# Two residual graph layers with layer norm over a sparse adjacency

A Trainium2 kernel in Tile, and a series of changes to it. Each change is traced through the code, then its result is given.

The kernel first reads `adj` in chunks of 128 rows; VectorE records in `mk` which 64-column windows of each row hold a nonzero, and rank matmuls with `max` and `match_replace` turn this into lists of up to 512 row numbers per window. The first layer is computed densely for six row chunks; its other ten chunks and both Chebyshev hops multiply only the listed rows and the diagonal block. `gather_r` fetches the listed pieces of the adjacency by GpSimd indirect DMA into the `stage` buffers, and `keep_r` multiplies them by `has` into `rc` and `rct`; `listed_rows` gathers the feature rows into the buffers of `Y` and accumulates in PSUM. Waits are generated from the accesses to each buffer, and tiles of one tag share the pool's slots. If the lists miss a row, `over` selects a dense path that recomputes both layers from `y0_d`.

## The reference

~~~python
import numpy as np
import jax
import jax.numpy as jnp
def _softmax(x, axis=-1):
    return jax.nn.softmax(x, axis=axis)
def _gelu(x):
    return jax.nn.gelu(x, approximate=True)
def _silu(x):
    return jax.nn.silu(x)
def _sigmoid(x):
    return jax.nn.sigmoid(x)
def _layernorm(x, axis=-1, eps=1e-5):
    m = jnp.mean(x, axis=axis, keepdims=True)
    v = jnp.var(x, axis=axis, keepdims=True)
    return (x - m) / jnp.sqrt(v + eps)
def _scatter_add(tgt, idx, src, axis=0):
    return tgt.at[idx].add(src)
def _segment_sum(src, seg, n):
    return jax.ops.segment_sum(src, seg, n)
kernel_name = 'mk_adj_resnorm_d2_adj_128_c1771d'
def setup_inputs(seed: int = 0):
    np.random.seed(seed)
    _w = jnp.asarray
    def _rec_inputs():
        import jax
        import jax.numpy as jnp
        _gk = jax.random.key(seed)
        x = -0.0005207 + 1.001 * jax.random.normal(jax.random.fold_in(_gk, 1), (8, 2048, 128), jnp.float32)
        _a = jax.random.bernoulli(jax.random.fold_in(_gk, 2), 0.00195312, (2048, 2048))
        _a = jnp.logical_or(_a, jnp.swapaxes(_a, -1, -2))
        _a = jnp.logical_or(_a, jnp.eye(2048, dtype=bool))
        _af = _a.astype(jnp.float32)
        _af = _af * jax.random.uniform(jax.random.fold_in(_gk, 3), (2048, 2048), jnp.float32, 0.05, 5.22011)
        adj = _af
        return x, adj
    x, adj = _rec_inputs()
    def _L0_gnn_setup():
        import jax, jax.numpy as jnp
        import numpy as np
        B, N, D, OUT = (8, 2048, 128, 128)
        key = jax.random.key(seed)
        k1, k2, k3, k4, k5, k6 = jax.random.split(key, 6)
        stdv = 1.0 / np.sqrt(OUT)
        inputs = jax.random.normal(k1, (B, N, D), dtype=jnp.float32)
        relation = jax.random.normal(k2, (N, N), dtype=jnp.float32)
        gl = 1.0 / np.sqrt(2 * D + 1)
        g_w = jax.random.uniform(k3, (2 * D + 1,), minval=-gl, maxval=gl, dtype=jnp.float32)
        g_b = jax.random.uniform(k4, (), minval=-gl, maxval=gl, dtype=jnp.float32)
        weight = jax.random.uniform(k5, (D, OUT), minval=-stdv, maxval=stdv, dtype=jnp.float32)
        bias = jax.random.uniform(k6, (OUT,), minval=-stdv, maxval=stdv, dtype=jnp.float32)
        return {'inputs': inputs, 'relation': relation, 'g_w': g_w, 'g_b': g_b, 'weight': weight, 'bias': bias}
    _L0_gnn_all = _L0_gnn_setup()
    _L0_gnn_in = {k: v for k, v in _L0_gnn_all.items() if k in ('g_w', 'g_b', 'weight', 'bias', )}
    del _L0_gnn_all
    def _L1_gnn_setup():
        import jax, jax.numpy as jnp
        import numpy as np
        B, N, F_IN, F_OUT, ORDERS = (32, 2048, 128, 128, 2)
        NUM_MATRICES = 2 * ORDERS + 1
        def _cheb_hops(x0, A, orders):
            hops = []
            x1 = jnp.einsum('bnf,nw->bwf', x0, A)
            hops.append(x1)
            xk_1, xk_2 = (x1, x0)
            for _ in range(2, orders + 1):
                x2 = 2.0 * jnp.einsum('bnf,nw->bwf', xk_1, A) - xk_2
                hops.append(x2)
                xk_1, xk_2 = (x2, xk_1)
            return hops
        key = jax.random.key(seed)
        k1, k2, k3, k4, k5 = jax.random.split(key, 5)
        X = jax.random.normal(k1, (B, N, F_IN), dtype=jnp.float32)
        A1 = jax.random.uniform(k2, (N, N), dtype=jnp.float32) * (2.0 / N)
        A2 = jax.random.uniform(k3, (N, N), dtype=jnp.float32) * (2.0 / N)
        stdv = 1.0 / np.sqrt(F_OUT)
        Theta1 = jax.random.uniform(k4, (F_IN * NUM_MATRICES, F_OUT), dtype=jnp.float32, minval=-stdv, maxval=stdv)
        bias = jax.random.uniform(k5, (F_OUT,), dtype=jnp.float32, minval=-stdv, maxval=stdv)
        return {'X': X, 'A1': A1, 'A2': A2, 'Theta1': Theta1, 'bias': bias}
    _L1_gnn_all = _L1_gnn_setup()
    _L1_gnn_in = {k: v for k, v in _L1_gnn_all.items() if k in ('Theta1', 'bias', )}
    del _L1_gnn_all
    return {
        "x": x,
        "adj": adj,
        "L0_gnn_g_w": _L0_gnn_in["g_w"],
        "L0_gnn_g_b": _L0_gnn_in["g_b"],
        "L0_gnn_weight": _L0_gnn_in["weight"],
        "L0_gnn_bias": _L0_gnn_in["bias"],
        "L1_gnn_Theta1": _L1_gnn_in["Theta1"],
        "L1_gnn_bias": _L1_gnn_in["bias"],
    }
def reference(x, adj, L0_gnn_g_w, L0_gnn_g_b, L0_gnn_weight, L0_gnn_bias, L1_gnn_Theta1, L1_gnn_bias):
    import jax
    import jax.numpy as jnp
    def _L0_gnn_ref(inputs, relation, g_w, g_b, weight, bias):
        import jax, jax.numpy as jnp
        import numpy as np
        B, N, D, OUT = (8, 2048, 128, 128)
        b, n, d = inputs.shape
        w_j = g_w[:d]
        w_i = g_w[d:2 * d]
        w_r = g_w[2 * d]
        sj = inputs @ w_j
        si = inputs @ w_i
        res = si[:, :, None] + sj[:, None, :] + relation[None] * w_r + g_b
        agg = jnp.einsum('bij,bjd->bid', res, inputs)
        return agg @ weight + bias
    def _L1_gnn_ref(X, A1, A2, Theta1, bias):
        import jax, jax.numpy as jnp
        import numpy as np
        B, N, F_IN, F_OUT, ORDERS = (32, 2048, 128, 128, 2)
        NUM_MATRICES = 2 * ORDERS + 1
        def _cheb_hops(x0, A, orders):
            hops = []
            x1 = jnp.einsum('bnf,nw->bwf', x0, A)
            hops.append(x1)
            xk_1, xk_2 = (x1, x0)
            for _ in range(2, orders + 1):
                x2 = 2.0 * jnp.einsum('bnf,nw->bwf', xk_1, A) - xk_2
                hops.append(x2)
                xk_1, xk_2 = (x2, xk_1)
            return hops
        xs = [X] + _cheb_hops(X, A1, ORDERS) + _cheb_hops(X, A2, ORDERS)
        x = jnp.stack(xs, axis=2)
        b, n = (X.shape[0], X.shape[1])
        x = x.reshape(b, n, -1)
        out = jax.nn.relu(x @ Theta1 + bias)
        return out
    x = _layernorm(x + _L0_gnn_ref(x, adj, L0_gnn_g_w, L0_gnn_g_b, L0_gnn_weight, L0_gnn_bias), axis=-1)
    x = _layernorm(x + _L1_gnn_ref(x, adj, adj, L1_gnn_Theta1, L1_gnn_bias), axis=-1)
    return x
~~~

## The kernel

This version passes the check below.

~~~python
from contextlib import ExitStack
import concourse.bass as bass
import concourse.tile as tile
from concourse import mybir
from concourse.masks import make_identity
from concourse._compat import with_exitstack
F32 = mybir.dt.float32
I32 = mybir.dt.int32
AF = mybir.ActivationFunctionType
ALU = mybir.AluOpType
AX = mybir.AxisListType
EPS = 1e-5
@with_exitstack
def kernel_body(
    ctx: ExitStack,
    tc: tile.TileContext,
    x: bass.AP,
    adj: bass.AP,
    g_w: bass.AP,
    g_b: bass.AP,
    weight: bass.AP,
    bias0: bass.AP,
    theta: bass.AP,
    bias1: bass.AP,
    out: bass.AP,
):
    nc = tc.nc
    P = 128
    B, N, D = x.shape
    NC = N // P
    NG = NC // 4
    HB = B // 2
    BD = B * D
    TW = 64
    NW = N // TW
    KL = 4
    ND = 6
    PAD = 40000
    assert D == P and B == 8 and NW == 32
    y0_d = nc.dram_tensor("y0_d", (N, BD), F32).ap()
    rr_d = nc.dram_tensor("rr_d", (NC - ND, N, 2, P), F32).ap()
    u_d = nc.dram_tensor("u_d", (N, BD), F32).ap()
    y_d = nc.dram_tensor("y_d", (N, BD), F32).ap()
    xt_d = nc.dram_tensor("xt_d", (ND, P, BD), F32).ap()
    x1_d = nc.dram_tensor("x1_d", (N, BD), F32).ap()
    const = ctx.enter_context(tc.tile_pool(name="const", bufs=1))
    keep = ctx.enter_context(tc.tile_pool(name="keep", bufs=1))
    ypool = ctx.enter_context(tc.tile_pool(name="ypool", bufs=1))
    w4 = ctx.enter_context(tc.tile_pool(name="w4", bufs=5))
    w8 = ctx.enter_context(tc.tile_pool(name="w8", bufs=4))
    trp = ctx.enter_context(tc.tile_pool(name="trp", bufs=3))
    small = ctx.enter_context(tc.tile_pool(name="small", bufs=2))
    p_acc = ctx.enter_context(tc.tile_pool(name="p_acc", bufs=1, space=bass.MemoryType.PSUM))
    p_tr = ctx.enter_context(tc.tile_pool(name="p_tr", bufs=2, space=bass.MemoryType.PSUM))
    p_sm = ctx.enter_context(tc.tile_pool(name="p_sm", bufs=2, space=bass.MemoryType.PSUM))
    rc = keep.tile([P, NW, KL, TW], F32, name="rc")
    rct = keep.tile([P, NW - 2 * ND, KL, TW], F32, name="rct")
    idx = keep.tile([P, KL * NW], I32, name="idx")
    idr = keep.tile([P, KL * NW], I32, name="idr")
    idt = keep.tile([P, KL * NW], I32, name="idt")
    has = keep.tile([P, KL * NW], F32, name="has")
    over = keep.tile([1, 1], I32, name="over")
    Y = [ypool.tile([P, B, D], F32, name=f"Y{c}", tag=f"Y{c}") for c in range(NC)]
    stage = [keep.tile([P, 2 * KL * P], F32, name=f"stage{n}") for n in range(3)]
    bank = [p_acc.tile([P, HB, D], F32, name=f"acc{n}", tag=f"acc{n}") for n in range(4)]
    def rows4(name):
        return w4.tile([P, B, D], F32, name=name, tag="w4")
    def rows8(name, shape):
        return w8.tile(shape, F32, name=name, tag="w8")
    def flat(t):
        return t.rearrange("p b f -> p (b f)")
    ident = const.tile([P, P], F32)
    make_identity(nc, ident)
    w_sb = const.tile([P, D], F32)
    nc.scalar.dma_start(out=w_sb, in_=weight)
    wr = const.tile([P, 1], F32)
    nc.scalar.dma_start(out=wr, in_=g_w[2 * D:2 * D + 1][None, :].to_broadcast([P, 1]))
    gb = const.tile([P, 1], F32)
    nc.scalar.dma_start(out=gb, in_=g_b[None, :].to_broadcast([P, 1]))
    wx = const.tile([P, D + 2], F32)
    with nc.allow_non_contiguous_dma(reason="two columns of 128 numbers"):
        nc.scalar.dma_start(out=wx[:, D:D + 2], in_=g_w[0:2 * D].rearrange("(t p) -> p t", p=P))
    b0row = const.tile([1, D], F32)
    nc.scalar.dma_start(out=b0row, in_=bias0[None, :])
    b1bc = const.tile([P, 1, D], F32)
    nc.scalar.dma_start(out=b1bc[:, 0, :], in_=bias1[None, :].to_broadcast([P, D]))
    th = const.tile([P, 5, D], F32)
    nc.scalar.dma_start(out=th, in_=theta.rearrange("(m p) f -> p m f", p=P))
    nc.vector.tensor_scalar(wx[:, 0:D], w_sb, wr, None, op0=ALU.mult)
    nc.vector.tensor_add(th[:, 4, :], th[:, 2, :], th[:, 4, :])
    nc.vector.tensor_sub(th[:, 2, :], th[:, 0, :], th[:, 4, :])
    nc.vector.tensor_add(th[:, 0, :], th[:, 4, :], th[:, 4, :])
    nc.vector.tensor_add(th[:, 1, :], th[:, 1, :], th[:, 3, :])
    epst = const.tile([P, 1], F32)
    nc.vector.memset(epst, EPS)
    e8 = const.tile([1, B + 1], F32)
    nc.vector.memset(e8, 0.0)
    nc.vector.memset(e8[:, B:B + 1], 1.0)
    ones = const.tile([P, P], F32)
    nc.vector.memset(ones, 1.0)
    zero = const.tile([P, NW], F32)
    nc.vector.memset(zero, 0.0)
    sel = const.tile([P, 32], F32)
    nc.vector.tensor_add(sel, ident[:, 0:32], ident[:, 32:64])
    nc.vector.tensor_add(sel, sel, ident[:, 64:96])
    nc.vector.tensor_add(sel, sel, ident[:, 96:128])
    numi = const.tile([P, NC], I32)
    nc.gpsimd.iota(numi, pattern=[[P, NC]], base=1, channel_multiplier=1)
    num = const.tile([P, NC], F32)
    nc.vector.tensor_copy(num, numi)
    coli = const.tile([P, KL, NC, 2], I32)
    nc.gpsimd.iota(coli, pattern=[[0, KL], [1, NC], [0, 2]], base=0, channel_multiplier=0)
    col = const.tile([P, KL, NC, 2], F32)
    nc.vector.tensor_copy(col, coli)
    lti = const.tile([P, P], I32)
    nc.gpsimd.iota(lti, pattern=[[1, P]], base=1, channel_multiplier=0)
    lt = const.tile([P, P], F32)
    nc.vector.tensor_copy(lt, lti)
    nc.vector.tensor_scalar(lt, lt, num[:, 0:1], None, op0=ALU.is_ge)
    si = const.tile([P, NC, B + 1], F32)
    nc.vector.memset(si, 1.0)
    flip = [0]
    def evict(dst, src, dve=None):
        flip[0] ^= 1
        if flip[0] if dve is None else dve:
            nc.vector.tensor_copy(dst, src)
        else:
            nc.scalar.copy(dst, src)
    def transpose4(srcs, name, t=None, dve=None):
        pt = p_tr.tile([P, 4, P], F32, name=f"pt_{name}", tag="pt")
        for i, s in enumerate(srcs):
            nc.tensor.transpose(pt[:, i, :], s, ident)
        if t is None:
            t = trp.tile([P, 4, P], F32, name=f"tr_{name}", tag="tr")
        evict(t, pt, dve)
        return t
    def batches_t(src, name, dve=None):
        return [
            transpose4([src[:, h * HB + i, :] for i in range(4)], f"{name}_{h}", dve=dve)
            for h in range(2)
        ]
    def layernorm(z, name):
        st = small.tile([P, 4, B], F32, name=f"st_{name}", tag="st")
        nc.vector.tensor_reduce(st[:, 0], z, AX.X, ALU.add)
        nc.vector.tensor_scalar(st[:, 1], st[:, 0], 1.0 / D, None, op0=ALU.mult)
        nc.vector.tensor_sub(z, z, st[:, 1][:, :, None].to_broadcast([P, B, D]))
        for h in range(2):
            hs = slice(h * HB, (h + 1) * HB)
            sq = small.tile([P, HB, D], F32, name=f"sq_{name}_{h}", tag="sq", bufs=1)
            nc.scalar.activation(sq, z[:, hs, :], AF.Square)
            nc.vector.tensor_reduce(st[:, 2, hs], sq, AX.X, ALU.add)
        nc.scalar.activation(st[:, 3], st[:, 2], AF.Sqrt, bias=epst, scale=1.0 / D)
        rs = small.tile([P, B], F32, name=f"rs_{name}", tag="rs")
        nc.vector.reciprocal(rs, st[:, 3])
        nc.vector.tensor_mul(z, z, rs[:, :, None].to_broadcast([P, B, D]))
    def load_x(c, name, q):
        t = rows4(f"{name}{c}")
        q.dma_start(out=t, in_=x[:, c * P:(c + 1) * P, :].rearrange("b p f -> p b f"))
        return t
    def load_rows(c, name, a=None):
        if a is None:
            a = rows8(f"{name}{c}", [P, N])
        nc.sync.dma_start(out=a, in_=adj[c * P:(c + 1) * P, :])
        return a
    def transpose_rows(c, a, dve, at=None):
        if at is None:
            at = rows8(f"at{c}", [P, NC, P])
        for g in range(NG):
            transpose4(
                [a[:, (4 * g + i) * P:(4 * g + i + 1) * P] for i in range(4)], f"a{c}_{g}",
                at[:, 4 * g:4 * g + 4, :], dve,
            )
        return at
    rc2 = rc.rearrange("p w k f -> p (w k f)")
    rct2 = rct.rearrange("p w k f -> p (w k f)")
    ams = [rc2[:, n * N:(n + 1) * N] for n in range(3)]
    ats = [rct2[:, n * N:(n + 1) * N].rearrange("p (c i) -> p c i", i=P) for n in range(2)]
    s1 = rct2[:, 2 * N:2 * N + NC * 64].rearrange("p (c h m) -> p c h m", h=2, m=32)
    nc.vector.memset(s1, 0.0)
    nc.vector.memset(s1[:, :, :, 0:1], 1.0)
    pcs = [p_sm.tile([P, HB, D], F32, name=f"pcs{h}", tag="sm") for h in range(2)]
    def column_sums(c0, xs):
        for h in range(2):
            for j in range(4):
                nc.tensor.matmul(
                    pcs[h][32 * j:32 * j + 32], s1[:, c0 + j, h, :],
                    xs[c0 + j][:, h * HB:(h + 1) * HB, :],
                    start=(c0 == 0), stop=(c0 == NC - 4), skip_group_check=True,
                    tile_position=(0, 32 * j),
                )
    st3 = stage[2].rearrange("p (m c w) -> p m c w", m=2, c=NC)
    mk = st3[:, 0]
    mkt = st3[:, 1]
    nc.vector.memset(mkt[:, :, 0:2 * ND], 0.0)
    NA = 3
    first_at = {}
    def mask_rows(n, c):
        a = load_rows(c, "am", ams[n % 3])
        nc.vector.tensor_reduce(
            mk[:, c, :], a.rearrange("p (w f) -> p w f", f=TW), AX.X, ALU.max,
            apply_absolute_value=True,
        )
        if c < NA:
            first_at[c] = transpose_rows(c, a, False)
        if c >= ND:
            at = transpose_rows(c, a, False, ats[c % 2])
            nc.vector.tensor_reduce(
                mkt[:, :, 2 * c:2 * c + 2], at.rearrange("p j (t f) -> p j t f", f=TW), AX.X,
                ALU.max, apply_absolute_value=True,
            )
            nc.scalar.dma_start(
                out=rr_d[c - ND, :, 0, :].rearrange("(j p) i -> p j i", p=P), in_=at
            )
    xs = {}
    acc0 = bank[0:2]
    def y_chunk(c):
        xs[c] = load_x(c, "x", nc.sync)
        xt = batches_t(xs[c], f"x{c}", False)
        for b in range(0, B, 2):
            py = bank[2 + b // 2 % 2].rearrange("p b f -> p (b f)").rearrange(
                "p (i f) -> p i f", i=2
            )
            for i in range(2):
                nc.tensor.matmul(
                    py[:, i, 0:D + 2], xt[b // HB][:, (b + i) % HB, :], wx,
                    start=True, stop=True,
                )
            nc.scalar.copy(Y[c][:, b:b + 2, :], py[:, :, 0:D])
            nc.vector.tensor_scalar(
                s1[:, c, b // HB, 1 + b % HB:3 + b % HB], py[:, :, D], gb, None, op0=ALU.add
            )
            nc.scalar.copy(si[:, c, b:b + 2], py[:, :, D + 1])
        for h in range(2):
            nc.tensor.matmul(
                acc0[h], first_at[0][:, c, :], Y[c][:, h * HB:(h + 1) * HB, :],
                start=(c == 0), stop=False, skip_group_check=True,
            )
        if c % 4 == 3:
            column_sums(c - 3, xs)
    order = list(range(NA)) + list(range(ND, NC)) + list(range(NA, ND))
    for n, c in enumerate(order):
        mask_rows(n, c)
        if n % 2 == 0:
            y_chunk(n // 2)
    def si_t(c):
        pst = p_tr.tile([B + 1, P], F32, name=f"pst{c}", tag="pt")
        nc.tensor.transpose(pst, si[:, c, :], ident)
        sit = small.tile([B + 1, P], F32, name=f"sit{c}", tag="sit")
        nc.scalar.copy(sit, pst)
        return sit
    par = [0]
    def acc_pair():
        par[0] ^= 1
        return bank[2 * par[0]:2 * par[0] + 2]
    def rank1(c, accs):
        sit = si_t(c)
        for h in range(2):
            nc.tensor.matmul(
                accs[h], sit, ub[:, h * HB:(h + 1) * HB, :],
                start=False, stop=(c < ND), skip_group_check=True,
            )
    def finish0(c, accs, xr):
        x1 = rows4(f"z0_{c}")
        for h in range(2):
            hs = slice(h * HB, (h + 1) * HB)
            nc.vector.tensor_add(x1[:, hs, :], accs[h], xr[:, hs, :])
        layernorm(x1, f"0_{c}")
        return x1
    def make_u(c, z, xt):
        for h in range(2):
            transpose4([z[:, h * HB + i, :] for i in range(4)], f"p{c}_{h}",
                       xt[:, h * HB:(h + 1) * HB, :])
        if c < ND:
            nc.scalar.dma_start(out=xt_d[c], in_=flat(xt))
        u = rows4(f"u{c}")
        for h in range(2):
            pp = p_sm.tile([P, HB, D], F32, name=f"pp{c}_{h}", tag="sm")
            for i in range(HB):
                nc.tensor.matmul(
                    pp[:, i, :], xt[:, h * HB + i, :], th[:, 0, :], start=True, stop=True
                )
            nc.scalar.copy(u[:, h * HB:(h + 1) * HB, :], pp)
        nc.scalar.dma_start(out=u_d[c * P:(c + 1) * P, :], in_=flat(u))
    mk2 = mk.rearrange("p c w -> p (c w)")
    nc.vector.tensor_max(mk, mk, mkt)
    nc.vector.tensor_scalar(mk, mk, 0.0, None, op0=ALU.is_gt)
    for t in range(2):
        nc.vector.memset(mk2[:, t::2 * NC + 2], 0.0)
    nc.vector.tensor_mul(mkt, mk, num[:, :, None].to_broadcast([P, NC, NW]))
    rank = p_tr.tile([P, NC, NW], F32, name="rank", tag="pt")
    nc.tensor.matmul(rank, lt, mk, start=True, stop=False, skip_group_check=True)
    for c in range(NC - 1):
        nc.tensor.matmul(
            rank[:, c + 1:, :], ones, mk[:, c, None, :].to_broadcast([P, NC - 1 - c, NW]),
            start=False, stop=(c == NC - 2), skip_group_check=True,
        )
    LW, LH = 11, 9
    first = [-1, 2, 6, 9]
    enc = rc2[:, 3 * N:3 * N + KL * LW * NW].rearrange("p (k c w) -> p k c w", k=KL, c=LW)
    for k in range(KL):
        lo, hi = max(first[k], 0), min(first[k] + LW, NC)
        e = enc[:, k, lo - first[k]:hi - first[k], :]
        nc.vector.scalar_tensor_tensor(
            e, rank[:, lo:hi, :], float(P * k), mkt[:, lo:hi, :], op0=ALU.is_gt, op1=ALU.mult
        )
        nc.vector.scalar_tensor_tensor(
            e, rank[:, lo:hi, :], float(P * (k + 1)), e, op0=ALU.is_le, op1=ALU.mult
        )
    cand = rc2[:, 0:LW * P].rearrange("p (c n) -> p c n", n=P)
    for g in range(0, LW, 4):
        ng = min(4, LW - g)
        pm = p_tr.tile([P, 4, P], F32, name=f"pm{g}", tag="pt")
        for i in range(ng):
            for k in range(KL):
                nc.tensor.matmul(
                    pm[NW * k:NW * k + NW, i, :],
                    enc[:, k, g + i, :] if 0 <= first[k] + g + i < NC else zero, ident,
                    start=True, stop=True, skip_group_check=True, tile_position=(0, NW * k),
                )
        evict(cand[:, g:g + ng, :], pm[:, 0:ng, :], g != 4)
    lists = const.tile([P, P], F32)
    def list_round(r):
        top = lists[:, 8 * r:8 * r + 8]
        part = cand[:, LW - LH:, :] if r < P // 16 else cand[:, :LH, :]
        part = part.rearrange("p c n -> p (c n)")
        nc.vector.max(top, part)
        nc.vector.match_replace(part, top, part, 0.0)
    for c in range(NC):
        if c >= NC // 2:
            y_chunk(c)
            for r in range(2):
                list_round(2 * (c - NC // 2) + r)
        nc.scalar.dma_start(out=y0_d[c * P:(c + 1) * P, :], in_=flat(Y[c]))
    for c in range(ND, NC):
        nc.sync.dma_start(out=rr_d[c - ND, :, 1, :], in_=adj[:, c * P:(c + 1) * P])
    lq = const.tile([P, B * (B + 1)], F32)
    nc.vector.memset(lq, 0.0)
    lq3 = lq.rearrange("p (b m) -> p b m", b=B)
    cs4 = rows4("cs4")
    for h in range(2):
        evict(cs4[:, h * HB:(h + 1) * HB, :], pcs[h])
    pcq = p_tr.tile([P, B, 2], F32, name="pcq", tag="pt")
    for b in range(B):
        nc.tensor.matmul(
            pcq[:, b, :], cs4[:, b, :], sel[:, 0:2 + b % HB:1 + b % HB], start=True, stop=True
        )
    nc.vector.tensor_copy(lq[:, 0:(B - 1) * (B + 2) + 1:B + 2], pcq[:, :, 0])
    nc.vector.tensor_copy(lq3[:, :, B], pcq[:, :, 1])
    ub = const.tile([B + 1, B, D], F32)
    for h in range(2):
        pu = p_sm.tile([B + 1, HB, D], F32, name=f"pu{h}", tag="sm")
        for i in range(HB):
            nc.tensor.matmul(pu[:, i, :], lq3[:, h * HB + i, :], w_sb, start=True, stop=False)
            nc.tensor.matmul(pu[:, i, :], e8, b0row, start=False, stop=True)
        nc.vector.tensor_copy(ub[:, h * HB:(h + 1) * HB, :], pu)
    pl = p_tr.tile([P, KL * NW + 1], F32, name="pl", tag="pt")
    nc.tensor.transpose(pl[:, 0:P], lists, ident)
    nc.vector.tensor_scalar(has, pl[:, 0:P], 0.0, None, op0=ALU.is_gt)
    rown = const.tile([P, KL * NW], F32)
    nc.vector.tensor_scalar(
        rown, pl[:, 0:P], 0.0, float(PAD + 1), op0=ALU.is_equal, op1=ALU.mult
    )
    nc.vector.scalar_tensor_tensor(rown, pl[:, 0:P], -1.0, rown, op0=ALU.add, op1=ALU.add)
    nc.vector.tensor_copy(idx, rown)
    col2 = col.rearrange("p k c t -> p (k c t)")
    colt = const.tile([P, KL * NW], F32)
    row2 = const.tile([P, KL * NW], F32)
    nc.vector.tensor_scalar(row2, col2, float(ND), float(PAD), op0=ALU.is_lt, op1=ALU.mult)
    nc.vector.scalar_tensor_tensor(colt, col2, -float(ND), row2, op0=ALU.add, op1=ALU.add)
    nc.vector.scalar_tensor_tensor(row2, colt, float(N), rown, op0=ALU.mult, op1=ALU.add)
    nc.vector.tensor_copy(idt, row2)
    nc.vector.scalar_tensor_tensor(row2, rown, float(NC), col2, op0=ALU.mult, op1=ALU.add)
    nc.vector.tensor_copy(idr, row2)
    miss = const.tile([P, 2], F32)
    nc.vector.tensor_reduce(miss[:, 0:1], mk2, AX.X, ALU.add)
    nc.vector.tensor_reduce(miss[:, 1:2], has, AX.X, ALU.add)
    nc.vector.tensor_sub(miss[:, 0:1], miss[:, 0:1], miss[:, 1:2])
    nc.tensor.matmul(
        pl[0:1, P:P + 1], miss[:, 0:1], ones[:, 0:1], start=True, stop=True, skip_group_check=True
    )
    nc.vector.tensor_scalar(over, pl[0:1, P:P + 1], 0.5, None, op0=ALU.is_gt)
    def gather(out, src, ids, k, w, rows):
        nc.gpsimd.indirect_dma_start(
            out=out, out_offset=None, in_=src,
            in_offset=bass.IndirectOffsetOnAxis(ap=ids[:, k * NW + w:k * NW + w + 1], axis=0),
            bounds_check=rows - 1, oob_is_err=False,
        )
    adj128 = adj.rearrange("n (c f) -> (n c) f", f=P)
    rr128 = rr_d.rearrange("c n m f -> (c n) (m f)")
    for st in stage[:2]:
        nc.gpsimd.memset(st, 0.0)
    turn = [0, 0]
    def gather_r(c):
        m = 2 if c >= ND else 1
        parts = []
        for t in range(2):
            w = 2 * c + t
            if t == 0 or m == 2:
                st = stage[turn[1] % len(stage)]
                turn[1] += 1
            st4 = st.rearrange("p (n k m f) -> p n k m f", n=3 - m, k=KL, m=m)[:, t * (2 - m)]
            for k in range(KL):
                gather(
                    st4[:, k].rearrange("p m f -> p (m f)"), rr128 if m == 2 else adj128,
                    idt if m == 2 else idr, k, w, N * (NC - ND) if m == 2 else N * NC,
                )
            parts.append((w, st4[:, :, :, TW * t:TW * t + TW], m))
        return parts
    def keep_r(w, st, m):
        hw = has[:, w::NW][:, :, None].to_broadcast([P, KL, TW])
        if m == 2:
            tc.keep_in_program_order(nc.vector.tensor_mul(rct[:, w - 2 * ND], st[:, :, 0, :], hw))
        tc.keep_in_program_order(nc.vector.tensor_mul(rc[:, w], st[:, :, m - 1, :], hw))
    jobs = list(range(ND, NC)) + list(range(ND))
    waiting = []
    def next_job():
        for j in waiting:
            keep_r(*j)
        waiting[:] = gather_r(jobs.pop(0)) if jobs else []
    def keep_xt(c):
        return rows4(f"xt{c}")
    pending, accs, xr = None, acc0, load_x(0, "xr", nc.sync)
    rank1(0, accs)
    for c in range(ND):
        xr1, at1 = None, None
        if c + 1 < ND:
            xr1 = load_x(c + 1, "xr", nc.sync)
            at1 = first_at[c + 1] if c + 1 < NA else transpose_rows(
                c + 1, load_rows(c + 1, "ar"), None
            )
        if c >= 2:
            next_job()
        z = finish0(c, accs, xr)
        if c + 1 < ND:
            accs = acc_pair()
            for j in range(NC):
                if j == 8 and c >= 1:
                    next_job()
                for h in range(2):
                    nc.tensor.matmul(
                        accs[h], at1[:, j, :], Y[j][:, h * HB:(h + 1) * HB, :],
                        start=(j == 0), stop=False, skip_group_check=True,
                    )
            rank1(c + 1, accs)
        if c >= 1:
            next_job()
        if pending is not None:
            make_u(*pending)
        pending, xr = (c, z, rows4(f"xt{c}")), xr1
    def fetch(src, name, out=None):
        t = rows4(name) if out is None else out
        load = nc.sync.dma_start(out=flat(t), in_=src)
        if out is not None:
            tc.keep_in_program_order(load)
        return t
    NG4 = 12
    G = [flat(y) for y in Y[:NG4]]
    spare = Y[NG4:]
    for n in range(4):
        pair = rows8(f"x1p{n}", [P, 2, B, D])
        spare += [pair[:, 0], pair[:, 1]]
    for n in range((NW - 2 * ND) * KL * TW // BD):
        spare.append(rct2[:, n * BD:(n + 1) * BD].rearrange("p (b f) -> p b f", b=B))
    x1t = dict(zip(list(range(ND, NC)) + list(range(ND)), spare))
    own = {}
    def fetch_own(i, src, c):
        t = fetch(src[c * P:(c + 1) * P, :], f"own{i}_{c}")
        r = small.tile([P, P], F32, name=f"rd{i}_{c}", tag="rd", bufs=3)
        nc.sync.dma_start(
            out=r, in_=rr_d[c - ND, c * P:(c + 1) * P, 0, :] if i == 0
            else adj[c * P:(c + 1) * P, c * P:(c + 1) * P],
        )
        own[i, c] = t, r
    def own_rows(i, c, accs, start):
        t, r = own.pop((i, c))
        for h in range(2):
            nc.tensor.matmul(
                accs[h], r, t[:, h * HB:(h + 1) * HB, :], start=start, stop=False,
                skip_group_check=True,
            )
    def listed_rows(i, src, c, accs, ks):
        for k in ks:
            rows = min(first[k] + LW, NC) * P
            gs = []
            for t in range(2):
                g = G[turn[0] % NG4]
                turn[0] += 1
                gather(g, src[0:rows, :], idx, k, 2 * c + t, rows)
                gs.append(g)
            for h in range(2):
                for t in range(2):
                    w = 2 * c + t
                    nc.tensor.matmul(
                        accs[h][TW * t:TW * t + TW],
                        rc[:, w, k, :] if i else rct[:, w - 2 * ND, k, :],
                        gs[t][:, h * HB * D:(h + 1) * HB * D],
                        start=False, stop=(k == KL - 1), skip_group_check=True,
                        tile_position=(0, TW * t),
                    )
    with nc.allow_non_contiguous_dma(reason="512-byte rows of a diagonal block"):
        for c in range(ND, NC):
            fetch_own(0, y0_d, c)
            xr = load_x(c, "xs", nc.sync)
            if c > ND and c % 2 == 1 or not jobs:
                next_job()
            accs = acc_pair()
            own_rows(0, c, accs, True)
            rank1(c, accs)
            listed_rows(0, y0_d, c, accs, range(KL))
            make_u(*pending)
            z = finish0(c, accs, xr)
            pending = (c, z, x1t[c])
        assert not jobs and not waiting
        for c in range(ND):
            fetch(xt_d[c], f"xt_{c}", x1t[c])
        make_u(*pending)
        def hop(i, src):
            def begin(c):
                fetch_own(i, src, c)
                accs = acc_pair()
                for h in range(2):
                    for b in range(HB):
                        nc.tensor.matmul(
                            accs[h][:, b, :], x1t[c][:, h * HB + b, :], th[:, i, :],
                            start=True, stop=False, skip_group_check=True,
                        )
                own_rows(i, c, accs, False)
                return accs
            def end(c, accs):
                z = rows4(f"z{i}_{c}")
                for h in range(2):
                    hs = slice(h * HB, (h + 1) * HB)
                    if i == 1:
                        evict(z[:, hs, :], accs[h], h == 1)
                        continue
                    pt = p_tr.tile([P, HB, P], F32, name=f"pt_r{c}_{h}", tag="pt")
                    for b in range(HB):
                        nc.tensor.transpose(pt[:, b, :], x1t[c][:, h * HB + b, :], ident)
                    nc.vector.tensor_add(z[:, hs, :], accs[h], b1bc.to_broadcast([P, HB, D]))
                    nc.vector.scalar_tensor_tensor(
                        z[:, hs, :], z[:, hs, :], 0.0, pt, op0=ALU.max, op1=ALU.add
                    )
                if i == 1:
                    nc.scalar.dma_start(out=y_d[c * P:(c + 1) * P, :], in_=flat(z))
                else:
                    layernorm(z, f"1_{c}")
                    nc.scalar.dma_start(
                        out=out[:, c * P:(c + 1) * P, :].rearrange("b p f -> p b f"), in_=z
                    )
            early = [begin(0)]
            listed_rows(i, src, 0, early[0], (0, 1))
            early.append(begin(1))
            listed_rows(i, src, 1, early[1], (0, 1))
            for c in range(NC):
                if c < 2:
                    accs = early[c]
                    listed_rows(i, src, c, accs, (2, 3))
                else:
                    accs = begin(c)
                    listed_rows(i, src, c, accs, range(KL))
                end(c, accs)
        hop(1, u_d)
        hop(2, y_d)
    def blocks(name, src, c, tr):
        accs = acc_pair()
        for n in range(NC):
            rows = fetch(src[n * P:(n + 1) * P, :], f"{name}{c}_{n}")
            r = small.tile([P, P], F32, name=f"r{name}{c}_{n}", tag="rd", bufs=3)
            i, j = (c, n) if tr else (n, c)
            nc.sync.dma_start(out=r, in_=adj[i * P:(i + 1) * P, j * P:(j + 1) * P])
            if tr:
                pr = p_tr.tile([P, P], F32, name=f"pr{c}_{n}", tag="pt")
                nc.tensor.transpose(pr, r, ident)
                nc.vector.tensor_copy(r, pr)
            for h in range(2):
                nc.tensor.matmul(
                    accs[h], r, rows[:, h * HB:(h + 1) * HB, :],
                    start=(n == 0), stop=False, skip_group_check=True,
                )
        return accs
    many = nc.values_load(over, min_val=0, max_val=1)
    with tc.If(many == 1), nc.allow_non_contiguous_dma(reason="512-byte rows of a block"):
        for c in range(NC):
            xr = load_x(c, "xd", nc.sync)
            accs = blocks("d0", y0_d, c, True)
            rank1(c, accs)
            z = finish0(c, accs, xr)
            nc.scalar.dma_start(out=x1_d[c * P:(c + 1) * P, :], in_=flat(z))
            make_u(c, z, rows4(f"xtd{c}"))
        for i, src in ((1, u_d), (2, y_d)):
            for c in range(NC):
                x1 = fetch(x1_d[c * P:(c + 1) * P, :], f"x1_{i}_{c}")
                xt = batches_t(x1, f"q{i}_{c}", True)
                accs = blocks(f"d{i}", src, c, False)
                for h in range(2):
                    for b in range(HB):
                        nc.tensor.matmul(
                            accs[h][:, b, :], xt[h][:, b, :], th[:, i, :],
                            start=False, stop=(b == HB - 1), skip_group_check=True,
                        )
                z = rows4(f"zd{i}_{c}")
                for h in range(2):
                    hs = slice(h * HB, (h + 1) * HB)
                    if i == 1:
                        nc.scalar.copy(z[:, hs, :], accs[h])
                        continue
                    nc.vector.tensor_add(z[:, hs, :], accs[h], b1bc.to_broadcast([P, HB, D]))
                    nc.vector.scalar_tensor_tensor(
                        z[:, hs, :], z[:, hs, :], 0.0, x1[:, hs, :], op0=ALU.max, op1=ALU.add
                    )
                if i == 1:
                    nc.scalar.dma_start(out=y_d[c * P:(c + 1) * P, :], in_=flat(z))
                else:
                    layernorm(z, f"d_{c}")
                    nc.scalar.dma_start(
                        out=out[:, c * P:(c + 1) * P, :].rearrange("b p f -> p b f"), in_=z
                    )
_INS = [
    "x", "adj", "L0_gnn_g_w", "L0_gnn_g_b", "L0_gnn_weight", "L0_gnn_bias",
    "L1_gnn_Theta1", "L1_gnn_bias",
]
_OUTS = [((8, 2048, 128), "float32")]
def kernel(**inputs):
    import numpy as _np
    import concourse.bacc as _bacc
    import concourse.tile as _tile
    from concourse import mybir as _mybir
    from concourse.bass_utils import run_bass_kernel_spmd as _run
    nc = _bacc.Bacc("TRN2", target_bir_lowering=False, num_devices=1)
    arrays, args = {}, []
    for name in _INS:
        a = _np.atleast_1d(_np.ascontiguousarray(inputs[name]))
        arrays[f"in_{name}_dram"] = a
        args.append(nc.dram_tensor(f"in_{name}_dram", a.shape, _mybir.dt.from_np(a.dtype), kind="ExternalInput").ap())
    for i, (shape, dtype) in enumerate(_OUTS):
        dt = _mybir.dt.from_np(_np.dtype(dtype))
        args.append(nc.dram_tensor(f"out_{i}_dram", shape, dt, kind="ExternalOutput").ap())
    with _tile.TileContext(nc) as tc:
        kernel_body(tc, *args)
    r = _run(nc, [arrays], core_ids=[0])
    got = tuple(r.results[0][f"out_{i}_dram"] for i in range(len(_OUTS)))
    return got[0]
~~~

## The check

Each version is built for the chip and then run in the instruction-level simulator with its race detector on. The run must end, and the outputs must be finite and agree with the reference within bounds. A version can fail by a data race (a PSUM bank conflict among them), a semaphore race, a deadlock, NaN or inf, wrong values, a read of memory that it has not written, or a refusal by the build. The simulator fills memory that was never written with NaN and refuses most reads of bytes that still belong to an earlier tile. Tile gives a tile its slot at its first write; tiles of one tag take their slots in the order in which the code first writes them, while other ready work may be reordered; a deadlock over slots is found when the kernel is built.

## Change 1, to the kernel above

~~~diff
--- before.py
+++ after.py
@@ -188,9 +188,8 @@
                     start=(c0 == 0), stop=(c0 == NC - 4), skip_group_check=True,
                     tile_position=(0, 32 * j),
                 )
-    st3 = stage[2].rearrange("p (m c w) -> p m c w", m=2, c=NC)
-    mk = st3[:, 0]
-    mkt = st3[:, 1]
+    mk = const.tile([P, NC, NW], F32)
+    mkt = const.tile([P, NC, NW], F32)
     nc.vector.memset(mkt[:, :, 0:2 * ND], 0.0)
     NA = 3
     first_at = {}
~~~

The change moves `mk` and `mkt` from views of `stage[2]` into two tiles of their own in the `const` pool. Two things are to be checked: whether every byte of `stage[2]` that `keep_r` reads holds a finite number even where `gather` skips a row, and whether the two added tiles fit in SBUF beside all the other pools.

`for st in stage[:2]:` clears two of the three buffers. In the kernel above, `mk` and `mkt` cover all 2 × 16 × 32 = 1024 columns of `stage[2]`, so the masks leave finite numbers there. With both moved out, only gathers write `stage[2]`. An empty list slot gets a row number of 40000 or more through `PAD`, beyond `bounds_check`, and `oob_is_err=False` leaves its row unwritten. On average 425 of a window's 512 slots are filled, so `keep_r` would multiply NaN by a `has` of 0 and get NaN. That fault needs the program to run.

Each new tile takes 16 × 32 × 4 = 2048 bytes per partition, so `const` grows from 14.9 to 18.9 KiB. `keep` takes 66.0, `ypool` 64, `w4` 20, `w8` 32 and `trp` 6, which makes 207.0 KiB. `small`, opened last in SBUF, needs 4.8. The Trainium skill's page on SBUF leaves about 208 KiB usable per partition. About 1 KiB remains for `small`, so the pools cannot be placed and the build stops before any read of `stage[2]`.

Verdict: the build refuses it.

Result: the version was refused by the build.

~~~text
ValueError: Not enough space for pool "small" with 4.8125 kb per partition, max_allocated=0 in MemoryType.SB. There was 0.875 kb per partition left
  Pool allocated at kernel.py:52
  line 638, in kernel: kernel_body(tc, *args)
~~~

## Change 2, to the kernel above

~~~diff
--- before.py
+++ after.py
@@ -260,12 +260,11 @@
                 start=False, stop=(c < ND), skip_group_check=True,
             )
     def finish0(c, accs, xr):
-        x1 = rows4(f"z0_{c}")
         for h in range(2):
             hs = slice(h * HB, (h + 1) * HB)
-            nc.vector.tensor_add(x1[:, hs, :], accs[h], xr[:, hs, :])
-        layernorm(x1, f"0_{c}")
-        return x1
+            nc.vector.tensor_add(xr[:, hs, :], accs[h], xr[:, hs, :])
+        layernorm(xr, f"0_{c}")
+        return xr
     def make_u(c, z, xt):
         for h in range(2):
             transpose4([z[:, h * HB + i, :] for i in range(4)], f"p{c}_{h}",
@@ -318,7 +317,7 @@
                     start=True, stop=True, skip_group_check=True, tile_position=(0, NW * k),
                 )
         evict(cand[:, g:g + ng, :], pm[:, 0:ng, :], g != 4)
-    lists = const.tile([P, P], F32)
+    lists = rc2[:, N + 3 * P:N + 4 * P]
     def list_round(r):
         top = lists[:, 8 * r:8 * r + 8]
         part = cand[:, LW - LH:, :] if r < P // 16 else cand[:, :LH, :]
~~~

The change lets `finish0` add and normalise in place in `xr`, and places `lists` in columns of `rc2`. Two things are to be checked: whether the five `w4` slots suffice when each `xr` stays live until its `make_u`, and whether the columns given to `lists` are untouched by `ams`, `cand`, `enc` and `keep_r` while it is in use.

In the dense loop the `w4` tiles are first written in the order `xr0`, `xr1`, `xr2`, `xt0`, `u0`: two loads ahead, then `make_u(0)` during `c = 1`. That is five live tiles for five slots, since `z` is now `xr` itself and takes no slot. `xr3` is loaded at `c = 2`, after the transposes that last read `xr0`, so its slot is released by earlier code; each later trip repeats this count. From `c = 6` the live tiles are the pending `z`, `own`, `xr`, `u` and at most one `xt`, again five. The add reads and writes the same elements, and nothing reads the original `xr` afterwards.

`lists` occupies columns 2432 to 2559 of `rc2`. `cand` ends at 1408 and `enc` spans 6144 to 7551. `ams[1]` does cover the place, but its last load and reads lie in the mask loop, before `list_round`. All 16 rounds write 8 columns each, filling 128. `keep_r` writes there only for `w = 9`, from `has`, which is computed from the transpose that last reads `lists`.

Verdict: it passes the check.

Result: the version passed the check.

## Change 3, to the kernel above

~~~diff
--- before.py
+++ after.py
@@ -47,6 +47,7 @@
     keep = ctx.enter_context(tc.tile_pool(name="keep", bufs=1))
     ypool = ctx.enter_context(tc.tile_pool(name="ypool", bufs=1))
     w4 = ctx.enter_context(tc.tile_pool(name="w4", bufs=5))
+    stg = ctx.enter_context(tc.tile_pool(name="stg", bufs=2))
     w8 = ctx.enter_context(tc.tile_pool(name="w8", bufs=4))
     trp = ctx.enter_context(tc.tile_pool(name="trp", bufs=3))
     small = ctx.enter_context(tc.tile_pool(name="small", bufs=2))
@@ -61,7 +62,6 @@
     has = keep.tile([P, KL * NW], F32, name="has")
     over = keep.tile([1, 1], I32, name="over")
     Y = [ypool.tile([P, B, D], F32, name=f"Y{c}", tag=f"Y{c}") for c in range(NC)]
-    stage = [keep.tile([P, 2 * KL * P], F32, name=f"stage{n}") for n in range(3)]
     bank = [p_acc.tile([P, HB, D], F32, name=f"acc{n}", tag=f"acc{n}") for n in range(4)]
     def rows4(name):
         return w4.tile([P, B, D], F32, name=name, tag="w4")
@@ -188,9 +188,8 @@
                     start=(c0 == 0), stop=(c0 == NC - 4), skip_group_check=True,
                     tile_position=(0, 32 * j),
                 )
-    st3 = stage[2].rearrange("p (m c w) -> p m c w", m=2, c=NC)
-    mk = st3[:, 0]
-    mkt = st3[:, 1]
+    mk = const.tile([P, NC, NW], F32)
+    mkt = const.tile([P, NC, NW], F32)
     nc.vector.memset(mkt[:, :, 0:2 * ND], 0.0)
     NA = 3
     first_at = {}
@@ -387,17 +386,13 @@
         )
     adj128 = adj.rearrange("n (c f) -> (n c) f", f=P)
     rr128 = rr_d.rearrange("c n m f -> (c n) (m f)")
-    for st in stage[:2]:
-        nc.gpsimd.memset(st, 0.0)
-    turn = [0, 0]
     def gather_r(c):
         m = 2 if c >= ND else 1
         parts = []
         for t in range(2):
             w = 2 * c + t
             if t == 0 or m == 2:
-                st = stage[turn[1] % len(stage)]
-                turn[1] += 1
+                st = stg.tile([P, 2 * KL * P], F32, name=f"rg{w}", tag="st")
             st4 = st.rearrange("p (n k m f) -> p n k m f", n=3 - m, k=KL, m=m)[:, t * (2 - m)]
             for k in range(KL):
                 gather(
@@ -455,6 +450,7 @@
         return t
     NG4 = 12
     G = [flat(y) for y in Y[:NG4]]
+    turn = [0]
     spare = Y[NG4:]
     for n in range(4):
         pair = rows8(f"x1p{n}", [P, 2, B, D])
~~~

The change replaces the three `stage` buffers and their memsets by tiles from a two-slot pool `stg`, and gives `mk` and `mkt` tiles in `const`. Two things are to be checked: whether every element of a `stg` tile that `keep_r` reads has been written in that tile, and whether two slots serve the order in which `next_job` reads and gathers.

`gather_r` takes a fresh tile by `st = stg.tile([P, 2 * KL * P], F32, name=f"rg{w}", tag="st")`, and only `gather` writes it. An empty list slot has `rown` = -1 + 40001 = 40000, and `idt` adds at least 0 to that, above the bound of 20480 - 1; with `oob_is_err=False` the row is skipped. A window has 512 slots. At the density in `setup_inputs`, a row outside the diagonal block hits a 64-column window with probability 0.22, so about 425 of 1920 rows fill slots and the other slots stay empty.

The first job is `c = 6`, so the first tile lies in bytes that nothing has written. No memset covers it. `keep_r` reads all four `k` of it in `nc.vector.tensor_mul(rct[:, w - 2 * ND], st[:, :, 0, :], hw)`, and NaN times a `has` of 0 is NaN.

For the slots, `next_job` calls `keep_r` on every waiting part before `gather_r`. A job makes at most two tiles, so two slots serve this order. The space also balances: 12 KiB leave, 8 + 4 come in. The unwritten rows put NaN into the products.

Verdict: it produces NaN or inf.

Result: the version produced NaN or inf.

~~~text
NonfiniteError: rg12_1479 has 5376 nan elements, 16.40625%
~~~

## Change 4, to the kernel above

~~~diff
--- before.py
+++ after.py
@@ -61,7 +61,7 @@
     has = keep.tile([P, KL * NW], F32, name="has")
     over = keep.tile([1, 1], I32, name="over")
     Y = [ypool.tile([P, B, D], F32, name=f"Y{c}", tag=f"Y{c}") for c in range(NC)]
-    stage = [keep.tile([P, 2 * KL * P], F32, name=f"stage{n}") for n in range(3)]
+    stage = [keep.tile([P, 2 * KL * P], F32, name=f"stage{n}") for n in range(4)]
     bank = [p_acc.tile([P, HB, D], F32, name=f"acc{n}", tag=f"acc{n}") for n in range(4)]
     def rows4(name):
         return w4.tile([P, B, D], F32, name=name, tag="w4")
@@ -108,13 +108,15 @@
     nc.gpsimd.iota(numi, pattern=[[P, NC]], base=1, channel_multiplier=1)
     num = const.tile([P, NC], F32)
     nc.vector.tensor_copy(num, numi)
-    coli = const.tile([P, KL, NC, 2], I32)
+    rc2 = rc.rearrange("p w k f -> p (w k f)")
+    tmp = [rc2[:, NW * KL * TW - n * P:NW * KL * TW - (n - 1) * P] for n in range(1, 5)]
+    coli = tmp[0].bitcast(I32).rearrange("p (k c t) -> p k c t", k=KL, c=NC)
     nc.gpsimd.iota(coli, pattern=[[0, KL], [1, NC], [0, 2]], base=0, channel_multiplier=0)
-    col = const.tile([P, KL, NC, 2], F32)
+    col = tmp[1].rearrange("p (k c t) -> p k c t", k=KL, c=NC)
     nc.vector.tensor_copy(col, coli)
-    lti = const.tile([P, P], I32)
+    lti = tmp[2].bitcast(I32)
     nc.gpsimd.iota(lti, pattern=[[1, P]], base=1, channel_multiplier=0)
-    lt = const.tile([P, P], F32)
+    lt = tmp[3]
     nc.vector.tensor_copy(lt, lti)
     nc.vector.tensor_scalar(lt, lt, num[:, 0:1], None, op0=ALU.is_ge)
     si = const.tile([P, NC, B + 1], F32)
~~~

The change adds a fourth `stage` buffer and places `coli`, `col`, `lti` and `lt` in the last columns of `rc2`. Two things are to be checked: whether those columns are left alone by `enc` and `keep_r` until the last read of `col` and `lt`, and whether all four `stage` buffers hold finite numbers wherever `gather` skips a row.

The four views take columns 7680 to 8191 of `rc2`. `ams` ends at 6144 and `enc` at 7552. `keep_r` reaches them only for `w` = 30 and 31, in the job for `c = 15`. `lt` is last read by the `rank` matmul and `col` by the computation of `row2`; the products of `keep_r` come later in the code than both reads, and waits are generated from the accesses to `rc`, so they follow both reads. These columns hold.

`for st in stage[:2]:` clears buffers 0 and 1, and `mk` with `mkt` fills buffer 2. Nothing but gathers writes `stage[3]`, which `turn[1] % len(stage)` first picks for `w = 15`; rows skipped for empty list slots stay NaN there. That is a fault of the run.

The build comes first. `const` loses 4 × 512 bytes and falls to 12.9 KiB, while `keep` gains 4096 bytes and reaches 70.0. With `ypool` 64, `w4` 20, `w8` 32 and `trp` 6 the sum is 205.0 KiB. The Trainium skill's page on SBUF gives about 208 KiB usable. About 3 KiB remain, and `small` needs 4.8, so the pools cannot be placed.

Verdict: the build refuses it.

Result: the version was refused by the build.

~~~text
ValueError: Not enough space for pool "small" with 4.8125 kb per partition, max_allocated=0 in MemoryType.SB. There was 2.875 kb per partition left
  Pool allocated at kernel.py:52
  line 641, in kernel: kernel_body(tc, *args)
~~~

## Change 5, to the kernel above

~~~diff
--- before.py
+++ after.py
@@ -47,6 +47,7 @@
     keep = ctx.enter_context(tc.tile_pool(name="keep", bufs=1))
     ypool = ctx.enter_context(tc.tile_pool(name="ypool", bufs=1))
     w4 = ctx.enter_context(tc.tile_pool(name="w4", bufs=5))
+    stg = ctx.enter_context(tc.tile_pool(name="stg", bufs=2))
     w8 = ctx.enter_context(tc.tile_pool(name="w8", bufs=4))
     trp = ctx.enter_context(tc.tile_pool(name="trp", bufs=3))
     small = ctx.enter_context(tc.tile_pool(name="small", bufs=2))
@@ -188,9 +189,8 @@
                     start=(c0 == 0), stop=(c0 == NC - 4), skip_group_check=True,
                     tile_position=(0, 32 * j),
                 )
-    st3 = stage[2].rearrange("p (m c w) -> p m c w", m=2, c=NC)
-    mk = st3[:, 0]
-    mkt = st3[:, 1]
+    mk = const.tile([P, NC, NW], F32)
+    mkt = const.tile([P, NC, NW], F32)
     nc.vector.memset(mkt[:, :, 0:2 * ND], 0.0)
     NA = 3
     first_at = {}
@@ -387,17 +387,13 @@
         )
     adj128 = adj.rearrange("n (c f) -> (n c) f", f=P)
     rr128 = rr_d.rearrange("c n m f -> (c n) (m f)")
-    for st in stage[:2]:
-        nc.gpsimd.memset(st, 0.0)
-    turn = [0, 0]
     def gather_r(c):
         m = 2 if c >= ND else 1
         parts = []
         for t in range(2):
             w = 2 * c + t
             if t == 0 or m == 2:
-                st = stage[turn[1] % len(stage)]
-                turn[1] += 1
+                st = stg.tile([P, 2 * KL * P], F32, name=f"rg{w}", tag="st")
             st4 = st.rearrange("p (n k m f) -> p n k m f", n=3 - m, k=KL, m=m)[:, t * (2 - m)]
             for k in range(KL):
                 gather(
@@ -455,6 +451,7 @@
         return t
     NG4 = 12
     G = [flat(y) for y in Y[:NG4]]
+    turn = [0]
     spare = Y[NG4:]
     for n in range(4):
         pair = rows8(f"x1p{n}", [P, 2, B, D])
~~~

The change makes `gather_r` take its buffers from a new two-slot pool `stg`, drops the `stage` memsets while keeping the `stage` allocation, and gives `mk` and `mkt` tiles in `const`. Two things are to be checked: whether all pools together fit in a partition of SBUF, and whether each `stg` tile is written everywhere that `keep_r` reads it.

Pools are opened in the order `const`, `keep`, `ypool`, `w4`, `stg`, `w8`, `trp`, `small`. `const` holds 14.9 KiB per partition and gains 2 × 2048 bytes for `mk` and `mkt`, making 18.9. `keep` still includes the three `stage` buffers of 4 KiB and takes 66.0. `ypool` has 16 × 4 = 64, `w4` 5 × 4 = 20, and `stg` 2 × 4 = 8. That sums to 177.0 KiB before `w8`.

The Trainium skill's page on SBUF puts the usable part of a partition at about 208 KiB, so 31 KiB remain. `w8` needs four slots of 2048 × 4 bytes, 32 KiB. It does not fit, with `trp` and `small` still to come, and the build is refused at that pool.

The second place holds a fault as well. `gather` skips a row whose index exceeds `bounds_check`, which every empty list slot has through `PAD`, and no memset covers a `stg` tile. `keep_r` would multiply the unwritten NaN by a `has` of 0. That needs a running program, and placement of the pools fails before one exists.

Verdict: the build refuses it.

Result: the version was refused by the build.

~~~text
ValueError: Not enough space for pool "w8" with 32 kb per partition, max_allocated=0 in MemoryType.SB. There was 30.875 kb per partition left
  Pool allocated at kernel.py:51
  line 636, in kernel: kernel_body(tc, *args)
~~~
